# A change to a kernel

A Trainium2 kernel in raw Bass. Each change is traced through the code before it is run; then its result is given, and at the end why.

## The inputs

The reference program's inputs, by name, type and shape:

~~~text
x: float32 [32, 256, 512]
adj: float32 [256, 256]
L0_gnn_wq: float32 [256]
L0_gnn_wk: float32 [256]
L0_gnn_bm: float32 [256]
L1_gnn_W_lang: float32 [512, 512]
L1_gnn_W_grav: float32 [512, 512]
L1_gnn_W_V: float32 [512, 512]
L1_gnn_W_O: float32 [512, 512]
L1_gnn_gate_logit: float32 []
L1_gnn_log_sigma: float32 []
L2_gnn_bias: float32 [512]
L3_gnn_W_lang: float32 [512, 512]
L3_gnn_W_grav: float32 [512, 512]
L3_gnn_W_V: float32 [512, 512]
L3_gnn_W_O: float32 [512, 512]
L3_gnn_gate_logit: float32 []
L3_gnn_log_sigma: float32 []
~~~

## The kernel

This version passes the check below. Parts that the changes do not touch are left out, as marked.

~~~python
from contextlib import ExitStack
import concourse.bass as bass
from concourse import mybir
from concourse.alu_op_type import AluOpType as ALU
F32 = mybir.dt.float32
F32R = mybir.dt.float32r
ACT = mybir.ActivationFunctionType
AX = mybir.AxisListType
P = 128
TILE_ORDER = (2, 1, 0, 3)
U = 512
EPS_LN = 1e-5
# ... lines 13 to 15 left out
def gnn_stack(nc, x, adj, wq, wk, bm, w1l, w1g, w1v, w1o, gate1, sigma1, bias2,
              w3l, w3g, w3v, w3o, gate3, sigma3, out):
    batches, nodes, feats = x.shape
    NT = nodes // P
    FT = feats // P
# ... lines 21 to 24 left out
    with ctx:
        def sbuf(name, shape, dtype=F32):
            return ctx.enter_context(nc.sbuf_tensor(name, shape, dtype))
# ... lines 28 to 31 left out
        ident = sbuf("ident", [P, P])
# ... lines 33 to 40 left out
        minus_bm = sbuf("minus_bm", [P, NT])
        minus_half = sbuf("minus_half", [P, NT])
# ... lines 43 to 50 left out
        X = [f[:, 0:2, :] for f in full]
        CUR = [f[:, 2:4, :] for f in full]
        M = [f[:, 4:8, :] for f in full]
        XS = [sbuf(f"xs{s}", [P, 4, U], F32R) for s in range(2)]
        ZS = [sbuf(f"zs{s}", [P, 8, U], F32R) for s in range(2)]
# ... lines 56 to 64 left out
        stats = [sbuf(f"stats{s}", [P, NT, 6]) for s in range(2)]
        mv = [sbuf(f"mv{s}", [P, NT, 2]) for s in range(2)]
        shift = [sbuf(f"shift{s}", [P, NT]) for s in range(2)]
# ... lines 68 to 73 stand in the diff
        deg = [sbuf(f"deg{s}", [P, 2, NT]) for s in range(2)]
        degm = [sbuf(f"degm{s}", [P, 2, NT]) for s in range(2)]
        rdeg = [sbuf(f"rdeg{s}", [P, 2, NT]) for s in range(2)]
        coef = [sbuf(f"coef{s}", [P, NT]) for s in range(2)]
        psum = [ctx.enter_context(nc.psum_tensor(f"psum{s}", [P, 4, U], F32)) for s in range(2)]
        XH = [t[:, 0:2, :] for t in XS]
        XL = [t[:, 2:4, :] for t in XS]
        def cut(t, a, b, width):
            return t[:, a:b, :].rearrange("p a (c w) -> p (a c) w", w=width)
        HTH = [cut(t, 0, 2, nodes) for t in XS]
        HTL = [cut(t, 2, 4, nodes) for t in XS]
        YTH = [cut(t, 2, 4, nodes) for t in ZS]
        YTL = [cut(t, 4, 6, nodes) for t in ZS]
        VH = [t[:, 0:2, :] for t in VS]
        VL = [t[:, 2:4, :] for t in VS]
        ATT = [[f[:, u, :] for u in (6, 7, 7, 5)] for f in full]
        ATH = [[t[:, u, :] for u in range(4)] for t in VS]
        ATL = [[t[:, u, :] for u in (0, 1, 6, 7)] for t in ZS]
        ZH = [[cut(t, 4 * k, 4 * k + 2, nodes) for k in range(2)] for t in ZS]
        ZL = [[cut(t, 4 * k + 2, 4 * k + 4, nodes) for k in range(2)] for t in ZS]
# ... lines 94 to 99 left out
        def squares(row):
            return row.rearrange("p (t m) -> p t m", m=P)
# ... lines 102 to 125 left out
        res_ready = sems("res_ready")
# ... lines 127 to 129 left out
        rstd_ready = sems("rstd_ready")
        sq_ready = sems("sq_ready")
        rn_ready = sems("rn_ready")
        shift_ready = sems("shift_ready")
        cur0_ready = sems("cur0_ready")
        cur1_ready = sems("cur1_ready")
# ... lines 136 to 139 left out
        zh_ready = sems("zh_ready")
        zl_ready = sems("zl_ready")
        gram_done = sems("gram_done")
        gram_copied = sems("gram_copied")
        sym_done = sems("sym_done")
# ... lines 145 to 156 left out
        kt_done = sems("kt_done")
# ... lines 158 to 163 left out
        stored = sems("stored")
# ... lines 165 to 210 left out
        def _(sp):
# ... lines 212 to 217 left out
            for n in range(2):
                src, dst, _, _ = loads[n]
                sp.dma_start(dst, src.rearrange("(t p) d -> p t d", p=P)).then_inc(w_loaded[n], 16)
                if n == 0:
                    sp.dma_start(X[0], x_tiles[:, 0:NT, :]).then_inc(x_loaded[0], 16)
# ... lines 223 to 225 left out
            sp.dma_start(bias2_row, bias2.unsqueeze(0).to_broadcast([P, U])).then_inc(small_loaded, 16)
            for l, (g, sg) in enumerate(((gate1, sigma1), (gate3, sigma3))):
                sp.dma_start(gate_in[:, l, 0:1], g.unsqueeze(0).to_broadcast([P, 1])).then_inc(small_loaded, 16)
                sp.dma_start(gate_in[:, l, 1:2], sg.unsqueeze(0).to_broadcast([P, 1])).then_inc(small_loaded, 16)
            for n in range(2, 8):
                src, dst, read, reads = loads[n]
                sp.wait_ge(read, reads)
                sp.dma_start(dst, src.rearrange("(t p) d -> p t d", p=P)).then_inc(w_loaded[n], 16)
            def load(s, j):
                sp.dma_start(X[s], x_tiles[:, bass.ds((j * 2 + s) * NT, NT), :]).then_inc(x_loaded[s], 16)
            def store(s, j):
                sp.wait_ge(cur0_ready[s], j * 3 + 3)
                sp.wait_ge(cur1_ready[s], j * 3 + 3)
                sp.dma_start(out_tiles[:, bass.ds((j * 2 + s) * NT, NT), :], CUR[s]).then_inc(stored[s], 16)
            sp.wait_ge(prep_pe, 28)
# ... lines 241 to 247 stand in the diff
            for s in range(2):
                store(s, TURNS - 1)
            for s in range(2):
                sp.wait_ge(stored[s], 16 * TURNS)
        @block.tensor
        def _(pe):
            mm = nc.tensor.matmul
            def product(dst, terms, late=1, wait=None):
                early = [(a[0], a[2]) for a in terms] + [(a[1], a[2]) if late else (a[0], a[3]) for a in terms]
                last = [(a[0], a[3]) if late else (a[1], a[2]) for a in terms]
# ... lines 258 to 261 left out
                for n, (a, b) in enumerate(last):
                    ins = mm(dst, a, b, start=False, stop=(n == len(last) - 1))
# ... lines 264 to 268 left out
            for c in range(NT):
                for o in range(NT):
                    last = flip(psum[1][:, 3, c * nodes + o * P:c * nodes + (o + 1) * P],
# ... lines 272 to 320 left out
            def k_rows(s, j):
                pe.wait_ge(kmat_ready[s], j + 1)
                for t in range(FT):
                    flip(psum[s][:, 2, t * P:(t + 1) * P], squares(M[s][:, 2, :])[:, t, :])
                flip(psum[s][:, 1, 0:P], M[s][:, 3, 0:P]).then_inc(kb_done[s], 1)
            def aggregate(s, j, tiles, jp=None):
                if jp is not None:
                    pe.wait_ge(res_ready[s], jp * 6 + 5)
                for t in tiles:
# ... lines 330 to 335 left out
                    for o, bank in enumerate((3, 0)):
                        last = mm(psum[s][:, bank, :], YTH[s][:, t, o * P:(o + 1) * P], ATL[s][t],
                                  start=False, stop=(t == FT - 1))
                        if t == FT - 1:
                            last.then_inc(agg_done[s], 1)
            def softmax_sums(s, j):
                pe.wait_ge(att_sum[s], j * 3 + 3)
                for t in range(FT):
                    last = mm(psum[s][:, 2, t:t + 1], ATT[s][0][:, t * P:(t + 1) * P], ones[:],
                              start=True, stop=True)
                last.then_inc(s_done[s], 1)
            def sum_rows(s, j):
                pe.wait_ge(smat_ready[s], j + 1)
                for t in range(FT):
                    last = flip(psum[s][:, 1, t * P:(t + 1) * P], squares(M[s][:, 3, :])[:, t, :])
                last.then_inc(rb_done[s], 1)
            def transpose_x(s, j, l):
                for n in range(NT):
                    pe.wait_ge((cur0_ready, cur1_ready)[n][s], j * 3 + (l + 1))
                    for h in range(2):
# ... lines 356 to 362 stand in the diff
                return psum[s][:, (3, 0, 1, 2)[2 * kind + e // 2], (e % 2) * nodes:(e % 2 + 1) * nodes]
            def project_hi(s, j, l, kind, es):
# ... lines 365 to 373 left out
            def project_lo(s, j, l, kind, es):
                wh = w_hi[l]["lg"[kind]]
                for e in es:
                    cols = slice(e * P, (e + 1) * P)
                    for d in range(FT):
                        if kind == 0 and e == 0 and d % 2 == 0:
                            pe.wait_ge(htl_ready[s], j * 4 + (2 * l + d // 2 + 1))
# ... lines 381 to 391 stand in the diff
                        for n in range(NT):
# ... lines 393 to 399 stand in the diff
                for n in range(NT):
                    for m in range(NT):
                        last = mm(bank[:, n, m * P:(m + 1) * P], half[:, m, n * P:(n + 1) * P], ident[:],
                                  is_transpose=True, start=False, stop=(n == NT - 1 and m == NT - 1),
                                  skip_group_check=True)
                last.then_inc(sym_done[s], 1)
# ... lines 406 to 413 left out
            def values_tail(s, l, n):
                for i, (xh, xl, wh, wl) in enumerate(values_terms(s, l, n)):
                    last = mm(psum[s][:, 2 * n, :], xl, wh, start=False, stop=(i == FT - 1))
                last.then_inc(v_done[s], 1)
            def norm_rows(s, j, l):
                pe.wait_ge(mat_ready[s], j * 4 + (2 * l + 1))
                pe.wait_ge(vl_ready[s], j * 4 + (2 * l + 1))
                for t in range(NT):
                    last = flip(psum[s][:, 0, t * P:(t + 1) * P], squares(M[s][:, 2, :])[:, t, :])
                last.then_inc(bc_done[s], 1)
                pe.wait_ge(mat_ready[s], j * 4 + (2 * l + 2))
                for n in range(NT):
                    for t in range(NT):
                        last = mm(halves(psum[s][:, 1, :])[:, n, t * P:(t + 1) * P],
# ... lines 428 to 430 left out
            def transpose_k(s, j, l, lo_next=None):
# ... lines 432 to 434 left out
                for m in range(NT):
                    for n in range(NT):
                        last = flip(psum[s][:, 3, m * nodes + n * P:m * nodes + (n + 1) * P],
# ... lines 438 to 487 left out
            def middle_slot(s, js, l, r, jr):
# ... lines 489 to 493 left out
                project_lo(s, js, l, 1, (0, 1))
                transpose_k(r, jr, 0)
                project_hi(s, js, l, 1, (2, 3))
                project_lo(s, js, l, 1, (2, 3))
                mix_values(r, jr, 0)
                gram(s, js, l, 0)
                gram(s, js, l, 1)
# ... lines 501 to 507 left out
                values_tail(s, l, 1)
            def seam_slot(s, js, l, r, jr, jn):
# ... lines 510 to 525 stand in the diff
                project_lo(s, js, l, 1, (2, 3))
                if jr is not None:
                    mix_values(r, jr, 1, jn)
                if jn is not None:
                    aggregate(r, jn, (0, 1), jr)
                gram(s, js, l, 0)
# ... lines 532 to 540 stand in the diff
                values_tail(s, l, 0)
                values_head(s, l, 1)
                values_tail(s, l, 1)
# ... lines 544 to 562 left out
        def _(act):
            def run(dst, src, func=ACT.Copy, **kw):
                return nc.scalar.activation(dst, src, func, **kw)
            def split_weight(i):
# ... lines 567 to 570 left out
                for h in range(2):
                    part = slice(2 * h, 2 * h + 2)
# ... lines 573 to 582 left out
            def mirror(q):
                for t in range(1, FT):
                    act.wait_ge(mirror_pe, 3 * (q // 4 * 2 + q % 4) + t)
                    run(hi_of[jobs[q]][:, t, 0:t * P], psum[1][:, t, 0:t * P]).then_inc(mirror_out, 1)
            def gates():
                act.wait_ge(small_loaded, 16 * 7)
                for l in range(2):
                    run(gate_tmp[:, l, 0:1], gate_in[:, l, 0:1], ACT.Exp, scale=-1.0).then_inc(gate_exp, 1)
                    run(inv_s2[l][:], gate_in[:, l, 1:2], ACT.Exp, scale=-2.0).then_inc(gate_exp, 1)
            def split_x(s, j):
                act.wait_ge(x_loaded[s], j * 16 + 16)
                act.wait_ge(v_done[s], j * 4)
                for n in range(NT):
                    run(XH[s][:, n, :], X[s][:, n, :]).then_inc(xh_ready[s], 1)
            def split_adj_x(s, j):
                for n, t in enumerate(TILE_ORDER):
                    act.wait_ge(yt_done[s], j * 4 + (n + 1))
                    run(YTH[s][:, t, :], psum[s][:, t, 0:nodes]).then_inc(yth_ready[s], 1)
            def softmax_columns(s, j):
                act.wait_ge(dq_ready[s], j + 1)
# ... lines 603 to 608 stand in the diff
            def softmax_exp(s, j, row):
                act.wait_ge(rows_ready[s], j * 2 + (row + 1))
                run(M[s][:, 1 - row, :], M[s][:, 1 - row, :], ACT.Exp, scale=SLOPE - 1.0).then_inc(rows_exp[s], 1)
            def low_slope(s, j, t):
# ... lines 613 to 617 left out
                run(ATT[s][t], M[s][:, 1, :], scale=b_col[s][:, t:t + 1]).then_inc(btmp_ready[s], 1)
            def split_att(s, j, t):
# ... lines 620 to 622 left out
                run(ATH[s][t], ATT[s][t]).then_inc(ath_ready[s], 1)
            def sum_row(s, j):
                act.wait_ge(rb_done[s], j + 1)
                run(M[s][:, 0, :], psum[s][:, 1, :]).then_inc(rrow_ready[s], 1)
            def shift_x(s, j):
                act.wait_ge(xl_ready[s], j * 2 + 2)
                for o in range(NT):
                    run(X[s][:, o, :], X[s][:, o, :], ACT.Identity, bias=bm_col[:, o:o + 1]).then_inc(xb_ready[s], 1)
# ... lines 631 to 640 stand in the diff
                    run(XH[s][:, h, :], psum[s][:, 1 + h, :]).then_inc(hth_ready[s], 1)
            def split_z(s, j, l, kind, part):
                act.wait_ge(z_done[s], j * 8 + (4 * l + 2 * kind + part + 1))
                run(ZS[s][:, 4 * kind + part, :],
                    psum[s][:, (3, 0, 1, 2)[2 * kind + part], :]).then_inc(zh_ready[s], 1)
            def copy_gram(s, j, l, kind):
                act.wait_ge(gram_done[s], j * 4 + (2 * l + kind + 1))
                run(M[s][:, (1, 3)[kind], :], psum[s][:, (3, 1)[kind], :]).then_inc(gram_copied[s], 1)
            def split_v(s, j, l, n):
                act.wait_ge(v_done[s], j * 4 + (2 * l + n + 1))
                run(VH[s][:, n, :], psum[s][:, 2 * n, :]).then_inc(vh_ready[s], 1)
            def gauss(s, j, l):
                act.wait_ge(dist_done[s], j * 2 + (l + 1))
                for n in range(NT):
                    run(halves(M[s][:, 1, :])[:, n, :], halves(psum[s][:, 1, :])[:, n, :], ACT.Exp,
                        scale=inv_s2[l][:], bias=gbias[s][:, n:n + 1]).then_inc(gauss_ready[s], 1)
            def mix_gauss(s, j, l):
                m = halves(M[s][:, 1, :])
                for n in range(NT):
                    act.wait_ge(gmask_ready[s], j * 4 + (2 * l + n + 1))
                    run(m[:, n, :], m[:, n, :], scale=mix[l][:, 1:2]).then_inc(gmix_ready[s], 1)
            def split_kt(s, j, l):
                act.wait_ge(kt_done[s], j * 2 + (l + 1))
                run(ZS[s][:, 0, :], psum[s][:, 3, :]).then_inc(kth_ready[s], 1)
            def split_x2(s, j):
# ... lines 666 to 676 stand in the diff
                split_att(s, j, 1)
            def attention_end(s, j):
# ... lines 679 to 682 left out
            def start():
                split_weight(0)
                split_x(0, 0)
                prepare(0)
                split_weight(1)
                split_adj_x(0, 0)
                mirror(0)
                prepare(1)
                softmax_columns(0, 0)
# ... lines 692 to 697 stand in the diff
                split_weight(3)
                gates()
# ... lines 700 to 703 left out
                sum_row(0, 0)
# ... lines 705 to 711 left out
            def middle_slot(s, js, l, r, jr):
                gauss(r, jr, 0)
                mix_gauss(r, jr, 0)
                split_z(s, js, l, 0, 0)
                split_z(s, js, l, 0, 1)
                split_z(s, js, l, 1, 0)
                split_kt(r, jr, 0)
                split_z(s, js, l, 1, 1)
# ... lines 720 to 723 left out
                split_v(s, js, l, 0)
                split_xt(r, jr, 1)
                split_v(s, js, l, 1)
            def seam_slot(s, js, l, r, jr, jn):
                if jn is not None:
                    split_x(r, jn)
# ... lines 730 to 744 stand in the diff
                if jn is not None:
# ... lines 746 to 754 stand in the diff
                if jn is not None:
                    normalise(r, jn, 0)
                split_v(s, js, l, 1)
                if jn is not None:
                    split_xt(r, jn, 0)
            def tail(r, j):
                gauss(r, j, 1)
                mix_gauss(r, j, 1)
                split_kt(r, j, 1)
# ... lines 764 to 777 left out
        def _(dve):
            tt = nc.vector.tensor_tensor
            ts = nc.vector.tensor_scalar
            stt = nc.vector.scalar_tensor_tensor
# ... lines 782 to 825 left out
            def prepare(q, tiles=range(FT)):
                hi, lo = hi_of[jobs[q]], lo_of[jobs[q]]
                for t in tiles:
                    dve.wait_ge(prep_hi, 4 * q + t + 1)
                    if jobs[q][0] in "lg":
                        own_cols, rest = slice(t * P, (t + 1) * P), slice((t + 1) * P, U)
                        ins = stt(lo[:, t, own_cols], psum[1][:, t, own_cols], 0.5, plain(diag_hi(lo, t)),
                                  ALU.mult, ALU.subtract)
                        if t < FT - 1:
                            ins = low(lo[:, t, rest], psum[1][:, t, rest], hi[:, t, rest])
                    else:
                        ins = low(lo[:, t, :], psum[1][:, t, :], hi[:, t, :])
                    ins.then_inc(prep_out, 1)
            def split_weight(i):
                kind, _ = parts[i]
                for h in range(2):
                    dve.wait_ge(w_rounded, 2 * i + h + 1)
                    part = slice(2 * h, 2 * h + 2)
                    low(part_lo[kind][:, part, :], part_nat[kind][:, part, :],
                        part_hi[kind][:, part, :]).then_inc(w_split, 1)
            def norm_stats(s, j, layer, tiles=range(NT)):
                for n in tiles:
                    if layer == 2:
                        dve.wait_ge(l2_done[s], j * 2 + (n + 1))
# ... lines 850 to 856 stand in the diff
                    dve.wait_ge(stats_ready[s], j * 8 + (2 * layer + n + 1))
                    nc.vector.bn_aggr(mv[s][:, n, :], stats[s][:, n, :]).then_inc(mean_ready[s], 1)
                dve.wait_ge(mean_ready[s], j * 8 + (2 * layer + 2))
# ... lines 860 to 869 stand in the diff
                    t = TILE_ORDER[n]
                    dve.wait_ge(yth_ready[s], j * 4 + (n + 1))
                    low(YTL[s][:, t, :], psum[s][:, t, 0:nodes], YTH[s][:, t, :]).then_inc(ytl_ready[s], 1)
                lo(0)
                lo(1)
                dve.wait_ge(yth_ready[s], j * 4 + 4)
                own(s, j, nc.vector.tensor_copy(qk[s][:], psum[s][:, :, nodes:nodes + 2]))
                own(s, j, nc.vector.reduce_max(qmax_col[s][:], qk[s][:, :, 0], AX.X))
                nc.vector.tensor_copy(squares(M[s][:, 2, :]), qk[s][:, :, 1:2].to_broadcast([P, FT, P]))
                nc.vector.tensor_copy(M[s][:, 3, 0:P],
                                      qmax_col[s][:].to_broadcast([P, P])).then_inc(kmat_ready[s], 1)
                lo(2)
                lo(3)
            def softmax_args(s, j):
                dve.wait_ge(kb_done[s], j + 1)
                own(s, j, nc.vector.reduce_max(qmax[s][:], psum[s][:, 1, 0:P], AX.X))
                ts(minus_qmax[s][:], qmax[s][:], -1.0, None, ALU.mult)
                ts(dq[s][:], qk[s][:, :, 0], qmax[s][:], None, ALU.subtract).then_inc(dq_ready[s], 1)
# ... lines 888 to 895 left out
            def split_x(s, j):
                for n in range(NT):
                    dve.wait_ge(xh_ready[s], j * 2 + (n + 1))
                    low(XL[s][:, n, :], X[s][:, n, :], XH[s][:, n, :]).then_inc(xl_ready[s], 1)
            def add_att(s, j, t):
# ... lines 901 to 903 left out
                tt(ATT[s][0], ATT[s][0], ATT[s][t], ALU.add).then_inc(att_sum[s], 1)
            def sum_squares(s, j):
                dve.wait_ge(s_done[s], j + 1)
                own(s, j, nc.vector.reciprocal(rsum[s][:], psum[s][:, 2, 0:FT]))
                nc.vector.tensor_copy(squares(M[s][:, 3, :]),
                                      rsum[s][:].unsqueeze(2).to_broadcast([P, FT, P])).then_inc(smat_ready[s], 1)
            def scale_agg(s, j):
                dve.wait_ge(rrow_ready[s], j + 1)
                for o, bank in enumerate((3, 0)):
                    dve.wait_ge(agg_done[s], j * 2 + (o + 1))
# ... lines 914 to 924 stand in the diff
                for h in range(2):
                    dve.wait_ge(hth_ready[s], j * 4 + (2 * l + h + 1))
                    low(XL[s][:, h, :], psum[s][:, 1 + h, :], XH[s][:, h, :]).then_inc(htl_ready[s], 1)
            def split_z(s, j, l, kind, part):
                dve.wait_ge(zh_ready[s], j * 8 + (4 * l + 2 * kind + part + 1))
                low(ZS[s][:, 4 * kind + 2 + part, :], psum[s][:, (3, 0, 1, 2)[2 * kind + part], :],
                    ZS[s][:, 4 * kind + part, :]).then_inc(zl_ready[s], 1)
            def split_v(s, j, l, n):
                dve.wait_ge(vh_ready[s], j * 4 + (2 * l + n + 1))
                low(VL[s][:, n, :], psum[s][:, 2 * n, :], VH[s][:, n, :]).then_inc(vl_ready[s], 1)
            def spread(s, kind):
                nc.vector.tensor_copy(
# ... lines 937 to 961 stand in the diff
                spread(s, 1)
            def kernel_rows(s, j, l):
                m = halves(M[s][:, 0, :])
                dve.wait_ge(masked_ready[s], j * 2 + (l + 1))
                dve.wait_ge(bc_done[s], j * 2 + (l + 1))
                for n in range(NT):
                    ins = stt(m[:, n, :], psum[s][:, 0, 0:nodes], rnq[s][:, 0, n:n + 1], m[:, n, :],
                              ALU.mult, ALU.mult, accum_out=deg[s][:, 0, n:n + 1])
                ins.then_inc(cos_ready[s], 1)
            def kernel_mix(s, j, l):
                dve.wait_ge(cos_ready[s], j * 2 + (l + 1))
                m, g = halves(M[s][:, 0, :]), halves(M[s][:, 1, :])
                for n in range(NT):
                    dve.wait_ge(gauss_ready[s], j * 4 + (2 * l + n + 1))
                    ins = stt(g[:, n, :], g[:, n, :], 1.0, adj_off[:, n, :], ALU.min, ALU.mult,
                              accum_out=deg[s][:, 1, n:n + 1])
                    ins.then_inc(gmask_ready[s], 1)
                dve.wait_ge(gmask_ready[s], j * 4 + (2 * l + 2))
                own(s, j, ts(degm[s][:], deg[s][:], EPS_KERNEL, None, ALU.max))
                own(s, j, nc.vector.reciprocal(rdeg[s][:], degm[s][:]))
                own(s, j, stt(coef[s][:], rdeg[s][:, 0, :], mix[l][:, 0:1], degm[s][:, 1, :],
                              ALU.mult, ALU.mult))
                for n in range(NT):
                    dve.wait_ge(gmix_ready[s], j * 4 + (2 * l + n + 1))
                    ins = stt(m[:, n, :], m[:, n, :], coef[s][:, n:n + 1], g[:, n, :], ALU.mult, ALU.add)
                ins.then_inc(k_ready[s], 1)
            def split_kt(s, j, l):
                dve.wait_ge(kth_ready[s], j * 2 + (l + 1))
# ... lines 990 to 996 stand in the diff
                for n in range(NT):
                    dve.wait_ge(x2h_ready[s], j * 2 + (n + 1))
                    stt(XL[s][:, n, :], CUR[s][:, n, :], rstd[s][:, n:n + 1], plain(XH[s][:, n, :]),
                        ALU.mult, ALU.subtract).then_inc(x2l_ready[s], 1)
            def start():
                split_weight(0)
                split_x(0, 0)
# ... lines 1004 to 1006 left out
                split_adj_x(0, 0)
                prepare(1)
                softmax_args(0, 0)
# ... lines 1010 to 1036 left out
            def middle_slot(s, js, l, r, jr):
# ... lines 1038 to 1040 left out
                split_z(s, js, l, 0, 0)
                split_z(s, js, l, 0, 1)
                split_z(s, js, l, 1, 0)
                split_kt(r, jr, 0)
                split_z(s, js, l, 1, 1)
                add_kv(r, jr, 0, 0)
                norm_stats(r, jr, 1, (0,))
                add_kv(r, jr, 0, 1)
                norm_stats(r, jr, 1, (1,))
                norm_var(r, jr, 1)
                squares_l(s, js, l)
                split_x2(r, jr)
                spread_l(s, js, l)
                norm_stats(r, jr, 2)
                norm_var(r, jr, 2)
# ... lines 1056 to 1088 stand in the diff
                if jr is not None:
                    add_kv(r, jr, 1, 1)
                split_z(s, js, l, 1, 1)
                if jn is not None:
                    attention(r, jn, 2)
                    attention(r, jn, 3)
                    split_att(r, jn, 2)
                    split_att(r, jn, 3)
# ... lines 1097 to 1121 stand in the diff
                    split_v(s, js, l, 1)
            def end_batch_links(s):
                assert links[s] in (0, DVE_LINKS), links
                links[s] = 0
            def tail(r, j):
                kernel_rows(r, j, 1)
                kernel_mix(r, j, 1)
                split_kt(r, j, 1)
                add_kv(r, j, 1, 0)
                add_kv(r, j, 1, 1)
                norm_stats(r, j, 3)
# ... lines 1133 to 1147 left out
        def _(pool):
            nc.gpsimd.memset(ident[:], 0.0).then_inc(zeros_ready, 1)
            pool.wait_ge(zeros_ready, 1)
            nc.gpsimd.affine_select(out=ident[:], in_=ident[:], compare_op=ALU.not_equal, fill=1.0, base=0,
# ... lines 1152 to 1158 stand in the diff
                                        ALU.pow).then_inc(rn_ready[s], 1)
            def middle_slot(s, js, l, r, jr):
# ... lines 1161 to 1205 left out
~~~

## The check

Each version is built for the chip and then run in the instruction-level simulator with its race detector on. The run must end, and the outputs must be finite and agree with the reference within bounds. A version can fail by a data race, a semaphore race, a deadlock, NaN or inf, wrong values, a read of memory that it has not written, or a refusal by the build. The simulator fills memory that was never written with NaN and refuses most reads of bytes that still belong to an earlier tile.

## Change 1, to the kernel above

~~~diff
--- before.py
+++ after.py
@@ -68,6 +68,8 @@
         veps = [sbuf(f"veps{s}", [P, NT]) for s in range(2)]
         sq_l = [sbuf(f"sq_l{s}", [P, NT]) for s in range(2)]
         rstd = [sbuf(f"rstd{s}", [P, NT]) for s in range(2)]
+        last_rstd = [sbuf(f"last_rstd{s}", [P, NT]) for s in range(2)]
+        last_shift = [sbuf(f"last_shift{s}", [P, NT]) for s in range(2)]
         diag = [sbuf(f"diag{s}", [P, 2, NT]) for s in range(2)]
         rnq = [sbuf(f"rnq{s}", [P, 2, NT]) for s in range(2)]
         gbias = [sbuf(f"gbias{s}", [P, NT]) for s in range(2)]
@@ -241,7 +243,7 @@
             load(1, 0)
             for i in range(TURNS - 1):
                 for s in range(2):
-                    sp.wait_ge(res_ready[s], i * 6 + 2)
+                    sp.wait_ge(res_ready[s], i * 6 + 4)
                     load(s, i + 1)
                 store(0, i)
                 store(1, i)
@@ -356,7 +358,7 @@
                         for d in range(2):
                             c = (2 * h + d) * P
                             last = flip(psum[s][:, 1 + h, d * nodes + n * P:d * nodes + (n + 1) * P],
-                                        CUR[s][:, n, c:c + P])
+                                        (X, CUR)[l][s][:, n, c:c + P])
                         if n == NT - 1:
                             last.then_inc(ht_done[s], 1)
             def project_bank(s, kind, e):
@@ -381,11 +383,12 @@
                         last = mm(project_bank(s, kind, e), wh[:, d, cols], HTL[s][:, d, :], start=False,
                                   stop=(e % 2 == 1 and d == FT - 1))
                 last.then_inc(z_done[s], 1)
-            def gram(s, j, l, kind):
-                pe.wait_ge(zl_ready[s], j * 8 + (4 * l + 2 * kind + 1))
-                pe.wait_ge(zh_ready[s], j * 8 + (4 * l + 2 * kind + 2))
+            def gram(s, j, l, kind, part=(0, 1)):
+                if 0 in part:
+                    pe.wait_ge(zl_ready[s], j * 8 + (4 * l + 2 * kind + 1))
+                    pe.wait_ge(zh_ready[s], j * 8 + (4 * l + 2 * kind + 2))
                 bank = psum[s][:, (3, 1)[kind], :]
-                for y in (ZH[s][kind], ZL[s][kind]):
+                for y in [(ZH, ZL)[h][s][kind] for h in part]:
                     for e in range(FT):
                         if y is ZL[s][kind] and e == 2:
                             pe.wait_ge(zl_ready[s], j * 8 + (4 * l + 2 * kind + 2))
@@ -393,7 +396,8 @@
                             last = mm(halves(bank)[:, n, :], y[:, e, n * P:(n + 1) * P], HTH[s][:, e, :],
                                       start=(y is ZH[s][kind] and e == 0 and n == 0),
                                       stop=(y is ZL[s][kind] and e == FT - 1 and n == NT - 1))
-                last.then_inc(gram_done[s], 1)
+                if 1 in part:
+                    last.then_inc(gram_done[s], 1)
             def symmetrise(s, j, l, kind):
                 pe.wait_ge(gram_copied[s], j * 4 + (2 * l + kind + 1))
                 bank, half = halves(psum[s][:, (3, 1)[kind], :]), halves(M[s][:, (1, 3)[kind], :])
@@ -510,16 +514,16 @@
                 if jr is not None:
                     norm_rows(r, jr, 1)
                 project_hi(s, js, l, 0, (0, 1, 2, 3))
-                project_lo(s, js, l, 0, (0, 1))
                 if jr is None:
                     pe.wait_ge(prep_out, 4 * len(jobs))
                 if jn is not None:
                     adj_x(r, jn)
+                project_lo(s, js, l, 0, (0, 1))
                 project_lo(s, js, l, 0, (2, 3))
+                if jn is not None:
+                    k_rows(r, jn)
                 project_hi(s, js, l, 1, (0, 1))
                 project_lo(s, js, l, 1, (0, 1))
-                if jn is not None:
-                    k_rows(r, jn)
                 if jr is not None:
                     transpose_k(r, jr, 1, jn)
                 project_hi(s, js, l, 1, (2, 3))
@@ -532,9 +536,10 @@
                 if jn is not None:
                     aggregate(r, jn, (2, 3))
                     softmax_sums(r, jn)
-                gram(s, js, l, 1)
+                gram(s, js, l, 1, (0,))
                 if jn is not None:
                     sum_rows(r, jn)
+                gram(s, js, l, 1, (1,))
                 symmetrise(s, js, l, 0)
                 values_head(s, l, 0)
                 symmetrise(s, js, l, 1)
@@ -603,6 +608,8 @@
                 run(a_col[s][:], dq[s][:], ACT.Exp)
                 run(b_col[s][:], dq[s][:], ACT.Exp, scale=SLOPE).then_inc(cols_exp[s], 1)
             def softmax_row(s, j, row):
+                if row == 1:
+                    act.wait_ge(kt_done[s], j * 2)
                 sign = (-1.0, 1.0)[1 - row]
                 run(M[s][:, 1 - row, :], psum[s][:, 2, :], ACT.Relu, scale=sign,
                     bias=(qmax, minus_qmax)[row][s][:]).then_inc(rows_ready[s], 1)
@@ -631,10 +638,11 @@
             def normalise(s, j, layer):
                 k = (0, None, 1, 2)[layer]
                 act.wait_ge(shift_ready[s], j * 3 + (k + 1))
+                scale, bias = (last_rstd, last_shift) if layer == 3 else (rstd, shift)
                 for n in ((0, 1) if layer == 3 else (1,)):
-                    src = psum[s][:, 2 + n, :] if layer == 2 else CUR[s][:, n, :]
-                    run(CUR[s][:, n, :], src, ACT.Identity, scale=rstd[s][:, n:n + 1],
-                        bias=shift[s][:, n:n + 1]).then_inc((cur0_ready, cur1_ready)[n][s], 1)
+                    src = psum[s][:, 2 + n, :] if layer == 2 else (CUR if layer else X)[s][:, n, :]
+                    run((CUR if layer else X)[s][:, n, :], src, ACT.Identity, scale=scale[s][:, n:n + 1],
+                        bias=bias[s][:, n:n + 1]).then_inc((cur0_ready, cur1_ready)[n][s], 1)
             def split_xt(s, j, l):
                 for h in range(2):
                     act.wait_ge(ht_done[s], j * 4 + (2 * l + h + 1))
@@ -666,11 +674,12 @@
                 act.wait_ge(rstd_ready[s], j * 4 + 2)
                 for n in range(NT):
                     run(XH[s][:, n, :], CUR[s][:, n, :], scale=rstd[s][:, n:n + 1]).then_inc(x2h_ready[s], 1)
-            def attention_start(s, j):
+            def softmax_rows(s, j):
                 softmax_row(s, j, 0)
                 softmax_row(s, j, 1)
                 softmax_exp(s, j, 0)
                 softmax_exp(s, j, 1)
+            def attention_start(s, j):
                 low_slope(s, j, 0)
                 low_slope(s, j, 1)
                 split_att(s, j, 0)
@@ -692,6 +701,7 @@
                 split_weight(2)
                 mirror(1)
                 prepare(2)
+                softmax_rows(0, 0)
                 attention_start(0, 0)
                 attention_end(0, 0)
                 prepare(3)
@@ -730,15 +740,16 @@
                 if jr is not None:
                     gauss(r, jr, 1)
                     mix_gauss(r, jr, 1)
+                if jn is not None:
+                    split_adj_x(r, jn)
                 split_z(s, js, l, 0, 0)
-                if jn is not None:
-                    split_adj_x(r, jn)
                 split_z(s, js, l, 0, 1)
+                if jn is not None:
+                    softmax_columns(r, jn)
+                    softmax_rows(r, jn)
+                if jr is not None:
+                    split_kt(r, jr, 1)
                 split_z(s, js, l, 1, 0)
-                if jn is not None:
-                    softmax_columns(r, jn)
-                if jr is not None:
-                    split_kt(r, jr, 1)
                 if jn is not None:
                     attention_start(r, jn)
                 split_z(s, js, l, 1, 1)
@@ -746,9 +757,9 @@
                     shift_x(r, jn)
                     attention_end(r, jn)
                 copy_gram(s, js, l, 0)
+                if jn is not None:
+                    sum_row(r, jn)
                 copy_gram(s, js, l, 1)
-                if jn is not None:
-                    sum_row(r, jn)
                 if jr is not None:
                     normalise(r, jr, 3)
                 split_v(s, js, l, 0)
@@ -850,7 +861,7 @@
                         src = psum[s][:, 2 + n, :]
                     else:
                         dve.wait_ge(res_ready[s], j * 6 + ((0, 1, None, 2)[layer] * 2 + n + 1))
-                        src = CUR[s][:, n, :]
+                        src = (CUR if layer else X)[s][:, n, :]
                     nc.vector.bn_stats(stats[s][:, n, :], src).then_inc(stats_ready[s], 1)
             def norm_var(s, j, layer):
                 for n in range(NT):
@@ -860,10 +871,11 @@
                 ts(veps[s][:], mv[s][:, :, 1], EPS_LN, None, ALU.add).then_inc(var_ready[s], 1)
             def norm_shift(s, j, layer):
                 dve.wait_ge(rstd_ready[s], j * 4 + (layer + 1))
-                stt(shift[s][:], mv[s][:, :, 0], -1.0, rstd[s][:], ALU.mult, ALU.mult).then_inc(shift_ready[s], 1)
+                scale, bias = (last_rstd, last_shift) if layer == 3 else (rstd, shift)
+                stt(bias[s][:], mv[s][:, :, 0], -1.0, scale[s][:], ALU.mult, ALU.mult).then_inc(shift_ready[s], 1)
             def normalise(s, j, layer):
-                src = psum[s][:, 2, :] if layer == 2 else CUR[s][:, 0, :]
-                ts(CUR[s][:, 0, :], src, mv[s][:, 0, 0:1], rstd[s][:, 0:1], ALU.subtract,
+                src = psum[s][:, 2, :] if layer == 2 else X[s][:, 0, :]
+                ts((CUR if layer else X)[s][:, 0, :], src, mv[s][:, 0, 0:1], rstd[s][:, 0:1], ALU.subtract,
                    ALU.mult).then_inc(cur0_ready[s], 1)
             def split_adj_x(s, j):
                 def lo(n):
@@ -914,11 +926,10 @@
                     tt(M[s][:, 1 + o, :], psum[s][:, bank, :], M[s][:, 0, :],
                        ALU.mult).then_inc(scaled_ready[s], 1)
             def add_x(s, j):
-                dve.wait_ge(stored[s], j * 16)
                 for o in range(NT):
                     dve.wait_ge(scaled_ready[s], j * 2 + (o + 1))
                     dve.wait_ge(xb_ready[s], j * 2 + (o + 1))
-                    ins = stt(CUR[s][:, o, :], M[s][:, 1 + o, :], minus_bm[:, o:o + 1], X[s][:, o, :],
+                    ins = stt(X[s][:, o, :], M[s][:, 1 + o, :], minus_bm[:, o:o + 1], X[s][:, o, :],
                               ALU.max, ALU.add)
                     ins.then_inc(res_ready[s], 1)
             def split_xt(s, j, l):
@@ -937,25 +948,26 @@
                     squares(M[s][:, 2, :])[:, NT * kind:NT * (kind + 1), :],
                     rnq[s][:, kind, :].unsqueeze(2).to_broadcast([P, NT, P])).then_inc(mat_ready[s], 1)
             def squares_l(s, j, l):
-                dve.wait_ge(sym_done[s], j * 4 + (2 * l + 1))
+                dve.wait_ge(gram_copied[s], j * 4 + (2 * l + 1))
                 for n in range(NT):
                     ins = nc.vector.tensor_tensor_reduce(
-                        squares(M[s][:, 2, :])[:, n, :], psum[s][:, 3, n * (nodes + P):n * (nodes + P) + P], ident[:],
-                        1.0, 0.0, ALU.mult, ALU.add, diag[s][:, 0, n:n + 1])
+                        squares(M[s][:, 2, :])[:, n, :], M[s][:, 1, n * (nodes + P):n * (nodes + P) + P], ident[:],
+                        2.0, 0.0, ALU.mult, ALU.add, diag[s][:, 0, n:n + 1])
                 own(s, j, ins)
                 ts(sq_l[s][:], diag[s][:, 0, :], EPS_KERNEL ** 2, None, ALU.max).then_inc(sq_ready[s], 1)
             def spread_l(s, j, l):
                 dve.wait_ge(rn_ready[s], j * 2 + (l + 1))
                 spread(s, 0)
-            def cosine_start(s):
+            def cosine_start(s, j, l):
+                dve.wait_ge(sym_done[s], j * 4 + (2 * l + 1))
                 stt(halves(M[s][:, 0, :]), halves(psum[s][:, 3, :]), 0.0, adj_off[:], ALU.max,
                     ALU.mult).then_inc(masked_ready[s], 1)
             def gauss_start(s, j, l):
-                dve.wait_ge(sym_done[s], j * 4 + (2 * l + 2))
+                dve.wait_ge(gram_copied[s], j * 4 + (2 * l + 2))
                 for n in range(NT):
                     ins = nc.vector.tensor_tensor_reduce(
-                        squares(M[s][:, 2, :])[:, 2 + n, :], psum[s][:, 1, n * (nodes + P):n * (nodes + P) + P], ident[:],
-                        1.0, 0.0, ALU.mult, ALU.add, diag[s][:, 1, n:n + 1])
+                        squares(M[s][:, 2, :])[:, 2 + n, :], M[s][:, 3, n * (nodes + P):n * (nodes + P) + P], ident[:],
+                        2.0, 0.0, ALU.mult, ALU.add, diag[s][:, 1, n:n + 1])
                 own(s, j, ins)
                 ts(gbias[s][:], diag[s][:, 1, :], -0.5, inv_s2[l][:], ALU.mult, ALU.mult)
                 own(s, j, ts(rnq[s][:, 1, :], diag[s][:, 1, :], -0.5, None, ALU.mult))
@@ -990,7 +1002,9 @@
                 low(ZS[s][:, 1, :], psum[s][:, 3, :], ZS[s][:, 0, :]).then_inc(ktl_ready[s], 1)
             def add_kv(s, j, l, n):
                 dve.wait_ge(kv_done[s], j * 4 + (2 * l + n + 1))
-                stt(CUR[s][:, n, :], psum[s][:, n, :], rdeg[s][:, 1, n:n + 1], CUR[s][:, n, :],
+                if l == 0 and n == 0:
+                    dve.wait_ge(stored[s], j * 16)
+                stt(CUR[s][:, n, :], psum[s][:, n, :], rdeg[s][:, 1, n:n + 1], (X, CUR)[l][s][:, n, :],
                     ALU.mult, ALU.add).then_inc(res_ready[s], 1)
             def split_x2(s, j):
                 dve.wait_ge(rstd_ready[s], j * 4 + 2)
@@ -1056,33 +1070,33 @@
                 norm_shift(r, jr, 2)
                 normalise(r, jr, 2)
                 gauss_start(s, js, l)
-                cosine_start(s)
+                cosine_start(s, js, l)
                 split_v(s, js, l, 0)
                 split_xt(r, jr, 1)
                 if s == 0:
                     split_v(s, js, l, 1)
             def seam_slot(s, js, l, r, jr, jn):
+                if jn is not None:
+                    split_x(r, jn)
                 if jr is not None:
                     kernel_rows(r, jr, 1)
-                if jn is not None:
-                    split_x(r, jn)
-                if jr is not None:
                     kernel_mix(r, jr, 1)
-                split_z(s, js, l, 0, 0)
                 if jn is not None:
                     end_batch_links(r)
                     split_adj_x(r, jn)
+                split_z(s, js, l, 0, 0)
+                if jn is not None:
+                    softmax_args(r, jn)
                 split_z(s, js, l, 0, 1)
+                if jr is not None:
+                    split_kt(r, jr, 1)
                 split_z(s, js, l, 1, 0)
-                if jn is not None:
-                    softmax_args(r, jn)
-                if jr is not None:
-                    split_kt(r, jr, 1)
-                if jr is not None:
-                    add_kv(r, jr, 1, 0)
                 if jn is not None:
                     attention(r, jn, 0)
                     attention(r, jn, 1)
+                if jr is not None:
+                    add_kv(r, jr, 1, 0)
+                if jn is not None:
                     split_att(r, jn, 0)
                     split_att(r, jn, 1)
                     add_att(r, jn, 1)
@@ -1097,25 +1111,28 @@
                     add_att(r, jn, 2)
                     add_att(r, jn, 3)
                 if jr is not None:
-                    norm_stats(r, jr, 3)
+                    norm_stats(r, jr, 3, (0,))
+                if jn is not None:
+                    sum_squares(r, jn)
+                if jr is not None:
+                    norm_stats(r, jr, 3, (1,))
                     norm_var(r, jr, 3)
-                if jn is not None:
-                    sum_squares(r, jn)
+                squares_l(s, js, l)
                 if jr is not None:
                     norm_shift(r, jr, 3)
-                squares_l(s, js, l)
                 if jn is not None:
                     scale_agg(r, jn)
+                if jn is not None:
                     add_x(r, jn)
                     norm_stats(r, jn, 0)
                     norm_var(r, jn, 0)
                 spread_l(s, js, l)
+                split_v(s, js, l, 0)
                 if jn is not None:
                     norm_shift(r, jn, 0)
                     normalise(r, jn, 0)
                 gauss_start(s, js, l)
-                split_v(s, js, l, 0)
-                cosine_start(s)
+                cosine_start(s, js, l)
                 if jn is not None:
                     split_xt(r, jn, 0)
                 if s == 1:
@@ -1152,7 +1169,7 @@
                                     pattern=[[-1, P]], channel_multiplier=1).then_inc(ident_ready, 1)
             def inverse_std(s, j, layer):
                 pool.wait_ge(var_ready[s], j * 4 + (layer + 1))
-                nc.gpsimd.tensor_tensor(rstd[s][:], veps[s][:], minus_half[:], ALU.pow).then_inc(rstd_ready[s], 1)
+                nc.gpsimd.tensor_tensor((last_rstd if layer == 3 else rstd)[s][:], veps[s][:], minus_half[:], ALU.pow).then_inc(rstd_ready[s], 1)
             def inverse_norm(s, j, l):
                 pool.wait_ge(sq_ready[s], j * 2 + (l + 1))
                 nc.gpsimd.tensor_tensor(rnq[s][:, 0, :], sq_l[s][:], minus_half[:],
~~~

### Trace

1. The hunks in order.
- New `last_rstd`, `last_shift`: two [P, NT] fp32 buffers per stream.
- SP: X reload gate goes from `i * 6 + 2` to `i * 6 + 4`.
- PE `transpose_x`: reads X for l=0, CUR for l=1.
- `gram`: split by `part`.
- PE seam: `adj_x` before `project_lo(0,1)`, `k_rows` earlier, `sum_rows` inside gram 1.
- ACT `softmax_row`: row 1 waits `kt_done >= 2j`.
- ACT `normalise`: layer 0 on X, layer 3 on the new buffers.
- ACT: `softmax_rows` split off and moved before `split_kt`; `split_adj_x` and `sum_row` earlier.
- DVE: `norm_stats`, `norm_shift`, `normalise`, `add_x` retargeted; `add_x` loses its `stored` wait; `add_kv` gains it.
- DVE `squares_l`, `gauss_start`: read M with scale 2.0, gated by `gram_copied`; `cosine_start` waits `sym_done`.
- DVE seam reordered. Pool writes `last_rstd` for layer 3.

2. New buffers. Pool writes `last_rstd` and raises `rstd_ready`; DVE waits for `j*4+4`, writes `last_shift` and raises `shift_ready`; ACT waits for `j*3+3` before reading both. Each name is written before its first read. Growth is 32 bytes per partition before padding.

3. X lifetime. `res_ready` gains 6 per turn, all on DVE: `add_x` 2, `add_kv` l=0 2, l=1 2. Is X still read after value 6i+4? Its last reader is `add_kv` l=0 n=1, which makes that increment. `transpose_x` l=0 precedes it through `kv_done`, and `normalise` precedes the transpose through `cur0_ready`/`cur1_ready`. Turn 0 gates at 4, turn 1 at 10; nothing outlives the gate.

4. CUR lifetime. For the new turn nothing writes CUR before `add_kv` l=0 n=0, which waits `stored[s] >= 16j`; n=1 follows on the same queue. Layers 1, 2 and 3 then use CUR or PSUM. Is there a cycle with SP? SP issues load(0,i+1), load(1,i+1), store(0,i), store(1,i). Load(1,i+1) needs stream 1's layer 0 kernel of turn i, which precedes stream 0's next turn. Store(0,i) needs the layer 3 normalise in stream 0's seam, before its next `add_kv`. Turn 0 waits for 0. No cycle appears.

5. The removed `stored` wait also ordered semaphore increments. `cur0_ready` goes to 3j+3 by ACT (layer 3) and to 3j+4 by DVE (layer 0 of jn). `store` waits for 3j+3. Can DVE's increment overtake ACT's and satisfy the store? `add_x` used to wait for a store that had itself waited for 3j+3. Now DVE runs `split_v(s, js, l, 0)` before `normalise(r, jn, 0)`. It waits on `vh_ready`, raised by ACT's `split_v(s, js, l, 0)`, which ACT issues after `normalise(r, jr, 3)`. The ScalarE queue is strict FIFO according to the Trainium skill's PSUM page, and the increment is on the later activation itself. So ACT's increment precedes DVE's. `cur1_ready` is raised by ACT alone.

6. Does that moved `split_v` deadlock? ACT's layer 3 normalise needs `norm_shift(r, jr, 3)`, earlier on DVE. ACT `split_v` 0 needs `v_done`; PE's printed `symmetrise` waits need only `gram_copied`. ACT's layer 0 normalise needs `norm_shift(r, jn, 0)`, after DVE `split_v`, whose supplier is earlier on ACT. It advances.

7. `stt` in `norm_shift` for jr,3 runs before `norm_stats(r, jn, 0)` replaces mv, and after `rstd_ready`, so Pool has finished reading veps. ACT's pending layer 3 reads use the separate buffers, so Pool's new `rstd` and DVE's new `shift` leave them intact.

8. `softmax_rows` earlier. Row 0 writes M[1]; its previous reader `kernel_mix` precedes `dq_ready`, awaited in `softmax_columns`. Row 1 writes M[0], read by `transpose_k(r, jr, 1)`; that raises `kt_done` to 2jr+2 = 2jn, exactly the new wait. PSUM bank 2 is filled by `k_rows` before `kb_done`, hence before `dq_ready`. PE reaches `transpose_k` after k_rows and project kind 1 (0,1); those banks need no later ACT read. The waits at the head of `transpose_k` are left out.

9. `k_rows` earlier on PE. It writes banks 2 and 1 after `kmat_ready`. DVE evacuated tiles 2 and 1 with `lo(0)`, `lo(1)` and copied qk before raising it. ACT split all four tiles before that, since DVE waited for `yth_ready` 4j+4. `adj_x` ahead of `project_lo` leaves an accumulation open in `psum[s]` while writing `psum[r]`: different tensors.

10. DVE seam. `softmax_args` follows `split_z(0,0)`: its `kb_done` needs PE `project_lo` (0,1), (2,3), supplied by finished `split_xt`. `split_kt` precedes `split_z(1,0)` on both ACT and DVE. `add_kv(1,0)` now follows attention 0 and 1; ACT issues `low_slope` 0 and 1 ahead of `split_att`, so attention does not require the residual. `aggregate` still waits `res_ready` jp*6+5. `end_batch_links` still lies between `kernel_mix` and `split_adj_x`.

11. `gram` in parts. Start is set only for ZH, e=0, n=0; part 1 continues with ZL and stops. Between them `sum_rows` writes `psum[r]` bank 1, while gram 1 is in `psum[s]` bank 1. `sum_rows` waits `smat_ready`, issued by DVE after only `norm_stats(3,(0,))`. ACT: copy_gram 0, sum_row, copy_gram 1 matches PE order. `add_kv` n=1 read `psum[r]` bank 1 before `sum_squares`, so that bank is free.

12. Diagonals. `copy_gram` stores G; the bank later becomes G + Gᵀ, diagonal 2G. Scale 2.0 on M gives the same value. Is M[1] or M[3] overwritten too soon? `gauss` writes M[1] after `dist_done`, which follows `mat_ready` 2 from `gauss_start`, issued after `squares_l`. M[3] is replaced only later, behind the same chain. M[2] output: PE readers finished, since `gram_copied` follows PE's gram. `cosine_start` reads bank 3 behind `sym_done` 2l+1. Operands are SBUF, legal for VectorE.

13. In place `add_x`: X is input and output with identical patterns, after `xb_ready`; `shift_x` waited for `xl_ready`, so the split reads are finished. `add_kv` l=0 takes one PSUM tensor and X from SBUF, inside VectorE's limit of one PSUM tensor input.

14. DVE `split_x` first in the seam: it waits `xh_ready`, whose ACT producer waited `v_done >= 4j`, so XS[r] is free. With jr None, `kt_done >= 0` holds, and prepared weights are awaited before `adj_x`.

15. Weighing. No printed line gives a certain or possible fault. The riskiest access is DVE's early `cur0_ready` increment after losing the `stored` wait; `split_v(s, js, l, 0)` before `normalise(r, jn, 0)` closes it through `vh_ready`. Remaining doubt lies in left-out waits of `adj_x`, `transpose_k` and `mix_values`. The forecast is a pass.

Verdict before the run: it passes the check (chance of passing: 82 in 100).

### Result

The version passed the check. It also gave the right result on a Trainium2 chip.

## Why change 1 passed

A near version failed with a data race:

~~~text
RaceCondition: Single-core race (core 0)
WRITE(full0) without proper synchronization with prior op READ(full0) which is PE instruction #1071, but this WRITE is only synchronized with PE instructions through #1053.
Prior Instruction I-1527 :  PE Matmult out=[dt.float32@psum0_set+1920:[[2048, 128], [1, 128]]] in=[dt.float32@ident_set:[[128, 128], [1, 128]], dt.float32@full0_set+2432:[[4096, 128], [1, 128]]] start_tensor_calc=True stop_tensor_calc=True is_transpose=True tile_size=(128, 128) tile_position=(0, 0)  update:S[kt_done0]++1
[cut]
~~~

From that version to this one (the hunks that bear on the fault; 17 others are left out):

~~~diff
--- before.py
+++ after.py
@@ -605,4 +609,6 @@
                 run(b_col[s][:], dq[s][:], ACT.Exp, scale=SLOPE).then_inc(cols_exp[s], 1)
             def softmax_row(s, j, row):
+                if row == 1:
+                    act.wait_ge(kt_done[s], j * 2)
                 sign = (-1.0, 1.0)[1 - row]
                 run(M[s][:, 1 - row, :], psum[s][:, 2, :], ACT.Relu, scale=sign,
~~~

The place most easily broken is the early `softmax_rows(r, jn)`. Row 1 writes `M[s][:, 0, :]`, which `transpose_k` of the previous turn still reads. In the old order ACT ran `split_kt(r, jr, 1)`, with `act.wait_ge(kt_done[s], ...)`, before the rows. The new order puts the rows first, and `act.wait_ge(kt_done[s], j * 2)` in `softmax_row` replaces that protection: two increments per turn, so 2jn means the layer 1 transpose of turn jr is complete.

`dq_ready` cannot stand in, because it covers PE only through `k_rows`, issued before `transpose_k`. The code decides this: the overwrite must wait for the reader's completion.

The near version lacks that wait. Its message names a PE transpose that reads full0 at 2432 = 2048 + 384, the last block of M row 0, writes psum0 at 1920 = 3·512 + 384 (bank 3), and updates `kt_done0`. That is the last flip of `transpose_k`. The writing instruction is cut off; likely it is the Relu of `softmax_row` row 1.

The trace in hindsight. Step 8 decided it, finding the M[0] conflict and its closing wait.

False statements:
- Step 7, "before `norm_stats(r, jn, 0)` replaces mv": `norm_stats` writes `stats`; `bn_aggr` in `norm_var` writes `mv`. The order still holds.
- Step 11, "after only `norm_stats(3,(0,))`": `sum_squares` also follows the attention adds and waits for `s_done`.

Step 15 ranked the `cur0_ready` increment as riskiest, while the near run broke at the `kt_done` wait. Steps 6, 8 and 15 leave open the unprinted parts of `values_head`, `transpose_k`, `adj_x` and `mix_values`; the pass settles those doubts for the checked runs, and the chip result was right.

To carry over. When a write is moved ahead of an instruction whose wait also protected the overwritten buffer, check that a semaphore its engine has already waited on by then covers the last reader's completion; if none does, put a new wait that covers that reader ahead of the write, as here.
